# A change to a kernel

A Trainium2 kernel in raw Bass. Each change is traced through the code before it is run; then its result is given, and at the end why.

## The inputs

From the reference program:

~~~python
kernel_name = 'mk_metaformer_d2_conv_nchw1024_r4_eab985'
~~~

The reference program's inputs, by name, type and shape:

~~~text
x: float32 [4, 256, 24, 24]
L0_conv_global_token: float32 [1, 1, 64]
L0_conv_in_proj_w: float32 [256, 64]
L0_conv_conv_w: float32 [128, 4]
L0_conv_conv_b: float32 [128]
L0_conv_x_proj_w: float32 [36, 128]
L0_conv_dt_proj_w: float32 [128, 4]
L0_conv_dt_proj_b: float32 [128]
L0_conv_A_log: float32 [128, 16]
L0_conv_D: float32 [128]
L0_conv_out_proj_w: float32 [64, 128]
L0_ffn_router_w: float32 [8, 256]
L0_ffn_w_gate: float32 [8, 256, 512]
L0_ffn_w_up: float32 [8, 256, 512]
L0_ffn_w_down: float32 [8, 512, 256]
L0_ffn_sg: float32 [256, 512]
L0_ffn_su: float32 [256, 512]
L0_ffn_sd: float32 [512, 256]
L1_conv_global_token: float32 [1, 1, 64]
L1_conv_in_proj_w: float32 [256, 64]
L1_conv_conv_w: float32 [128, 4]
L1_conv_conv_b: float32 [128]
L1_conv_x_proj_w: float32 [36, 128]
L1_conv_dt_proj_w: float32 [128, 4]
L1_conv_dt_proj_b: float32 [128]
L1_conv_A_log: float32 [128, 16]
L1_conv_D: float32 [128]
L1_conv_out_proj_w: float32 [64, 128]
L1_ffn_router_w: float32 [8, 256]
L1_ffn_w1: float32 [8, 256, 1024]
L1_ffn_b1: float32 [8, 1024]
L1_ffn_w2: float32 [8, 1024, 256]
L1_ffn_b2: float32 [8, 256]
~~~

## The kernel

This version passes the check below. Parts that the changes do not touch are left out, as marked.

~~~python
from contextlib import ExitStack
import concourse.bass as bass
from concourse import mybir
F32 = mybir.dt.float32
I32 = mybir.dt.int32
U32 = mybir.dt.uint32
ALU = mybir.AluOpType
ACT = mybir.ActivationFunctionType
AX_X = mybir.AxisListType.X
P = 128
B, C, H, W = 4, 256, 24, 24
HW = H * W
TT = 96
ROWS = TT // W
TPB = HW // TT
NT = B * TPB
R = 2
DM, DI, DS, DC, DR = C // 4, 128, 16, 4, 4
LSEQ = HW * R * R + 1
BANK = 512
CPB = 5
NCH = B * CPB
TC = 462
PAD = DC - 1
LPAD = PAD + CPB * TC
CW = TC + PAD
NG, DG = 4, 32
NM, NS = 4, 4
ITEMS = NG * NM
REP_ROWS = 2 * NG + 2 * NM
UBUFS = 4
BANKS = 5
STATE_BANK = [i % BANKS for i in range(ITEMS - 1)] + [2]
STATE_GAP = [min(n for n in range(1, ITEMS) if STATE_BANK[i - n] == STATE_BANK[i]) for i in range(ITEMS)]
AT_SILU, AT_EXP, AT_ONE, AT_LN, AT_BC, AT_DT, AT_R, AT_LR = 9, 12, 14, 15, 15, 8, 15, 15
START = 6
NE, TOPK = 8, (2, 1)
F0, F1 = 512, 1024
FC0, FC1 = F0 // P, F1 // P
STILES = B * HW // P
MAXT = B * HW // P
RTILES = TOPK[0] * B * HW // P + NE
SLOTS0 = (STILES + RTILES) * P
CAP = -(-3 * B * HW // (2 * NE))
CT = 108
CTILES = CAP // CT
assert CTILES * CT == CAP and RTILES % 2 == 0 and STILES % 2 == 0 and B * HW % P == 0
assert NE * CAP + B * HW <= SLOTS0
assert NS * DG == P and CPB * TC >= LSEQ and NG * DG == DI and NM * NS == DS and TC <= BANK
def memory(nc, ctx, phase, used):
    def sb(name, shape, dt=F32):
        return ctx.enter_context(nc.sbuf_tensor(f"{phase}_{name}", shape, dt))
    def ps(name, shape, dt=F32):
        return ctx.enter_context(nc.psum_tensor(f"{phase}_{name}", shape, dt))
    def sem(name):
        used.append(nc.alloc_semaphore(f"{phase}_{name}"))
        return used[-1]
    return sb, ps, sem
def phase_setup(nc, a, g):
    with ExitStack() as ctx:
        sb, ps, sem = memory(nc, ctx, "setup", g["used"])
        xc = sb("xc", [P, B * 2, HW])
        raw = [{n: sb(f"raw{l}_{n}", s) for n, s in (
            ("winT", [P, DI]), ("cw", [P, 2, DI]), ("alog", [P, ITEMS]),
# ... lines 65 to 77 left out
        def _(sp):
            for b in range(B):
# ... lines 80 to 97 left out
            routed = g["xs"][B * HW:SLOTS0, :].rearrange("(n p r) c -> n p (r c)", p=P, r=4)
# ... lines 99 to 102 left out
        def _(pool):
# ... lines 104 to 116 left out
            for k in range(NG):
                pool.tensor_copy(g["sel"][:, k, DG * k:DG * k + DG], g["fold"][:, :]).then_inc(sel_ready, 1)
        @block.tensor
        def _(pe):
            pe.wait_ge(ident_ready, 1)
            pe.wait_ge(x_loaded, 16 * B)
            for t in range(NT):
                if t >= 4:
                    pe.wait_ge(t_copied, t - 3)
                b, j = divmod(t, TPB)
# ... lines 127 to 135 left out
        def _(act):
            act.wait_ge(w_loaded, 16 * 2 * NW)
            for l in range(2):
                nc.scalar.activation(g["mamba"][l]["acol"][:, :], raw[l]["alog"][:, :], ACT.Exp).then_inc(exp_ready, 1)
                act.wait_ge(fold_multiplied, l + 1)
                nc.scalar.activation(g["mamba"][l]["wdt"][:, :], wp[:, l, 0:DI], ACT.Copy).then_inc(act_copied, 1)
        @block.vector
        def _(dve):
            for t in range(NT):
                dve.wait_ge(x_turned, t + 1)
                nc.vector.tensor_copy(g["T"][:, t, :], tp[0:TT, t % 4, 0:C]).then_inc(t_copied, 1)
            dve.wait_ge(w_loaded, 16 * 2 * NW)
            for l in range(2):
                dve.wait_ge(exp_ready, l + 1)
                m = g["mamba"][l]
                nc.vector.tensor_scalar(m["acol"][:, :], m["acol"][:, :], -1.0, None, ALU.mult).then_inc(vec_steps, 1)
                nc.vector.tensor_scalar(m["diag"][:, :], g["ident"][:, :], m["vec"][:, 2:3], None, ALU.mult).then_inc(vec_steps, 1)
                for pair in range(2):
                    nc.vector.tensor_tensor(m["wu"][:, pair, :], raw[l]["winT"][:, :], raw[l]["cw"][:, pair, :],
                                            ALU.mult).then_inc(vec_steps, 1)
def layernorm_stats(nc, dve, T, stats, mv, steps):
    for t in range(NT):
        nc.vector.bn_stats(stats[:, t, :], T[:, t, :]).then_inc(steps, 1)
    dve.wait_ge(steps, NT)
    for t in range(NT):
        nc.vector.bn_aggr(mv[:, t, :], stats[:, t, :]).then_inc(steps, 1)
def phase_sequence(nc, a, g, l):
    with ExitStack() as ctx:
        sb, ps, sem = memory(nc, ctx, f"seq{l}", g["used"])
        T = g["T"]
        stats, mv = sb("stats", [TT, NT, 6]), sb("mv", [TT, NT, 2])
        vare, rstd, mhalf = sb("vare", [TT, NT]), sb("rstd", [TT, NT]), sb("mhalf", [TT, NT])
        tn = sb("tn", [TT, 2, C])
        sq = sb("sq", [DM, B + 1, LPAD])
        token = sb("token", [DM, 1])
        tp = ps("tp", [DM, 2, 512])
        stat_steps, vare_ready, half_ready, rstd_ready = sem("stat_steps"), sem("vare_ready"), sem("half_ready"), sem("rstd_ready")
# ... lines 173 to 176 left out
        def _(pool):
            pool.memset(mhalf[:, :], -0.5).then_inc(half_ready, 1)
            pool.memset(sq[:, 0:B, 0:PAD], 0.0).then_inc(padded, 1)
            pool.memset(sq[:, 0:B, PAD + LSEQ:LPAD], 0.0).then_inc(padded, 1)
            pool.memset(sq[:, B, 0:CW], 0.0).then_inc(padded, 1)
            pool.wait_ge(token_loaded, 16)
            pool.tensor_copy(sq[:, 0:B, PAD:PAD + 1], token[:, :].unsqueeze(1).broadcast_to([DM, B, 1])).then_inc(padded, 1)
            pool.wait_ge(half_ready, 1)
            pool.wait_ge(vare_ready, 1)
            pool.tensor_tensor(rstd[:, :], vare[:, :], mhalf[:, :], ALU.pow).then_inc(rstd_ready, 1)
        @block.vector
        def _(dve):
            layernorm_stats(nc, dve, T, stats, mv, stat_steps)
            dve.wait_ge(stat_steps, 2 * NT)
            nc.vector.tensor_scalar(vare[:, :], mv[:, :, 1], 1e-6, None, ALU.add).then_inc(vare_ready, 1)
            dve.wait_ge(rstd_ready, 1)
            for t in range(NT):
                if t >= 2:
                    dve.wait_ge(turned, t - 1)
                nc.vector.tensor_scalar(tn[:, t % 2, :], T[:, t, :], mv[:, t, 0:1], rstd[:, t:t + 1],
                                        ALU.subtract, ALU.mult).then_inc(tn_ready, 1)
        @block.tensor
        def _(pe):
            for t in range(NT):
# ... lines 201 to 203 left out
                planes = tn[:, t % 2, :].rearrange("p (c q) -> p q c", q=R * R)
                for q in range(R * R):
                    mm = nc.tensor.transpose(tp[:, t % 2, q * TT:(q + 1) * TT], planes[:, q, :], g["ident"][0:TT, 0:TT])
                mm.then_inc(turned, 1)
        @block.scalar
        def _(act):
            for t in range(NT):
                b, j = divmod(t, TPB)
                act.wait_ge(turned, t + 1)
                at = PAD + 1 + j * TT * R * R
                dst = sq[:, b, at:at + TT * R * R].rearrange("c (h i w q) -> c i h w q", h=ROWS, i=R, w=W, q=R)
                src = tp[:, t % 2, 0:TT * R * R].rearrange("c (i q h w) -> c i h w q", i=R, q=R, h=ROWS, w=W)
                for i in range(R):
                    nc.scalar.activation(dst[:, i], src[:, i], ACT.Copy).then_inc(placed, 1)
        @block.sync
        def _(sp):
            sp.dma_start(token[:, :], a[f"L{l}_token"]).then_inc(token_loaded, 16)
            sp.wait_ge(padded, 4)
            for k in range(NCH, NCH + 3):
                sp.dma_start(g["seq"][k], sq[:, B, 0:CW]).then_inc(stored, 16)
            for b in range(B):
                sp.wait_ge(placed, 2 * TPB * (b + 1))
                for c in range(CPB):
                    sp.dma_start(g["seq"][CPB * b + c], sq[:, b, c * TC:c * TC + CW]).then_inc(stored, 16)
            sp.wait_ge(stored, 16 * (NCH + 3))
def phase_mamba(nc, a, g, l):
    with ExitStack() as ctx:
        sb, ps, sem = memory(nc, ctx, f"mamba{l}", g["used"])
        T, m, sel = g["T"], g["mamba"][l], g["sel"]
        xs = sb("xs", [P, CW - 1])
        u, sz = sb("u", [P, UBUFS, TC]), sb("sz", [P, UBUFS, TC])
        ab, ex, w1, ln, rx = sb("ab", [P, TC]), sb("ex", [P, TC]), sb("w1", [P, TC]), sb("ln", [P, TC]), sb("rx", [P, TC])
        rr, lr = sb("rr", [P, TC]), sb("lr", [P, TC])
        dd = sb("dd", [P, 2, TC])
        bc = sb("bc", [2 * DS, TC])
        rep = sb("rep", [P, 2 * REP_ROWS, TC])
        dbu, hc = sb("dbu", [P, 4, TC]), sb("hc", [P, 4, TC])
# ... lines 241 to 257 stand in the diff
            if isinstance(k, int):
                return tile[:, k % UBUFS, :]
            return tile[:, bass.ds(eng.snap(k % UBUFS), 1), :]
        @block.sync
        def _(sp):
            def load_xs(k):
                for s in range(2):
                    src = g["seq"][bass.ds(k, 1), :, s:s + CW - 1].rearrange("o c n -> (o c) n")
                    sp.dma_start(xs[s * DM:(s + 1) * DM, :], src).then_inc(xs_loaded, 16)
            def half(k):
                return k % 2 if isinstance(k, int) else sp.snap(k % 2)
# ... lines 269 to 275 stand in the diff
            def replicate(k):
                at = half(k)
                scr = g["scr"][bass.ds(at, 1), :, :]
                row = at * REP_ROWS if isinstance(k, int) else sp.snap(k % 2 * REP_ROWS)
                sp.wait_ge(scratch_stored, 32 * (k + 1))
                for s in range(NS):
                    src = scr[:, 0:2 * P, :].rearrange("o (w d) n -> d (o w) n", d=DG)
                    sp.dma_start(rep[s * DG:(s + 1) * DG, bass.ds(row, 2 * NG), :], src).then_inc(rep_loaded, 16)
                    src = scr[:, 2 * P:2 * P + 2 * DS, :].rearrange("o (w s) n -> s (o w) n", s=NS)[s:s + 1]
                    sp.dma_start(rep[s * DG:(s + 1) * DG, bass.ds(row + 2 * NG, 2 * NM), :],
                                 src.broadcast_to([DG, 2 * NM, TC])).then_inc(rep_loaded, 16)
            replicas = sp.alloc_register(f"replicas{l}")
            load_xs(0)
            for k in range(2):
                sp.wait_ge(front_mm, START + MMS * k + MM_Z)
# ... lines 291 to 294 left out
            with sp.Fori(0, NCH) as k:
                sp.reg_mul(replicas, k, 16 * REPS)
                sp.reg_add(replicas, replicas, 16 * REPS)
                replicas_before = sp.snap(replicas)
                items_before = START + ITEMS * k
# ... lines 300 to 304 left out
                sp.wait_ge(front_mm, START + MMS * (k + 2) + MM_Z)
                load_xs(k + 3)
                store(k + 2)
            sp.wait_ge(rep_loaded, 16 * REPS * (NCH + 1))
            sp.wait_ge(scratch_stored, 32 * (NCH + 2))
            sp.wait_ge(xs_loaded, 32 * (NCH + 3))
        @block.tensor
        def _(pe):
            for s in (front_mm, hc_summed, projected):
                pe.sem_inc(s, START)
            def prep_u(k):
                pe.wait_ge(xs_loaded, 32 * (k + 1))
                pe.wait_ge(front_act, START + ACTS * k)
                nc.tensor.matmul(front[:, 0, 0:TC], m["wu"][:, 0, :], xs[:, 0:TC], start=True, stop=False)
                nc.tensor.matmul(front[:, 0, 0:TC], m["wu"][:, 1, :], xs[:, 2:2 + TC],
                                 start=False, stop=True).then_inc(front_mm, 1)
            def prep_z(k):
                nc.tensor.matmul(front[:, 1, 0:TC], m["wz"][:, :], xs[:, 2:2 + TC],
                                 start=True, stop=True).then_inc(front_mm, 1)
            def prep_dt(k):
                pe.wait_ge(front_act, START + ACTS * k + A_Z)
                nc.tensor.matmul(front[:, 0, 0:TC], m["wdt"][:, :], chunk_of(pe, u, k),
                                 start=True, stop=True).then_inc(front_mm, 1)
            def prep_bc(k):
                nc.tensor.matmul(front[0:2 * DS, 1, 0:TC], m["wbc"][:, :], chunk_of(pe, u, k),
                                 start=True, stop=True).then_inc(front_mm, 1)
# ... lines 331 to 335 left out
            with pe.Fori(0, NCH) as k:
                pe.wait_ge(y_ready, START + k)
                nc.tensor.matmul(ysum[:, 0:TC], m["diag"][:, :], chunk_of(pe, u, k), start=True, stop=False)
                for i in range(ITEMS):
                    pe.wait_ge(hc_ready, START + ITEMS * k + i + 1)
                    nc.tensor.matmul(ysum[:, 0:TC], sel[:, i // NM, :], hc[:, i % 4, :],
                                     start=False, stop=(i == ITEMS - 1)).then_inc(hc_summed, 1)
                    if i == 0:
                        prep_u(k + 2)
                    if i == 1:
                        prep_z(k + 2)
                    if i == AT_DT:
                        prep_dt(k + 2)
                    if i == AT_DT + 1:
                        prep_bc(k + 2)
# ... lines 351 to 358 stand in the diff
                    mm = nc.tensor.matmul(out[:, q, :], yp[:, b % 2, q, j * TT:(j + 1) * TT], m["wout"][:, :],
                                          start=True, stop=True, skip_group_check=True)
                mm.then_inc(projected, 1)
        def planes(b, i):
            at = b * CPB * TC + 1
            src = y[:, at:at + HW * R * R].rearrange("d (h i w q) -> d i q h w", h=H, i=R, w=W, q=R)[:, i]
            return src, yp[:, b % 2, R * i:R * i + R, :].rearrange("d q (h w) -> d q h w", h=H)
        @block.scalar
        def _(act):
            act.sem_inc(front_act, START)
            act.sem_inc(decay_ready, START)
            at = act.alloc_register(f"act_row{l}")
            conv_b, dt_b = m["vec"][:, 0:1], m["vec"][:, 1:2]
            def out_of(tile, k):
                if isinstance(k, int):
                    return tile[:, k % UBUFS, :]
                act.reg_add(at, act.snap(k % UBUFS), 0)
                return tile[:, bass.ds(act.snap(at), 1), :]
            def prep_silu(k):
                act.wait_ge(front_mm, START + MMS * k + MM_Z)
                act.wait_ge(y_ready, START + k - UBUFS + 1)
                nc.scalar.activation(out_of(u, k), front[:, 0, 0:TC], ACT.Silu, bias=conv_b).then_inc(front_act, 1)
# ... lines 381 to 387 stand in the diff
                nc.scalar.activation(ex[:, :], ab[:, :], ACT.Exp, scale=-1.0).then_inc(front_act, 1)
            def prep_one(k):
                act.wait_ge(front_act, START + ACTS * k + A_EXP)
                nc.scalar.activation(w1[:, :], ex[:, :], ACT.Copy, bias=1.0).then_inc(front_act, 1)
            def prep_ln(k):
                nc.scalar.activation(ln[:, :], ex[:, :], ACT.Ln, bias=1.0).then_inc(front_act, 1)
            def prep_bc(k):
                act.wait_ge(front_mm, START + MMS * k + MM_BC)
                if not (isinstance(k, int) and k == 0):
                    act.wait_ge(scratch_stored, 32 * k)
                nc.scalar.activation(bc[:, :], front[0:2 * DS, 1, 0:TC], ACT.Copy).then_inc(front_act, 1)
# ... lines 399 to 404 left out
            with act.Fori(0, NCH // 2) as pair:
                for par in range(2):
                    k = pair * 2 + par
                    act.wait_ge(rep_loaded, 16 * REPS * (k + 1))
                    for i in range(ITEMS):
                        act.wait_ge(carry_done, START + ITEMS * k + i - STATE_GAP[i] + 1)
                        nc.scalar.activation(state[:, STATE_BANK[i], 0:TC], rep[:, par * REP_ROWS + i // NM, :], ACT.Exp,
                                             scale=m["acol"][:, i:i + 1]).then_inc(decay_ready, 1)
                        if i == AT_SILU:
                            prep_silu(k + 2)
                        if i == AT_EXP:
                            prep_exp(k + 2)
                        if i == AT_ONE:
                            prep_one(k + 2)
                        if i == AT_LN:
                            prep_ln(k + 2)
                        if i == AT_BC:
                            prep_bc(k + 2)
            for b in range(B):
# ... lines 424 to 474 stand in the diff
                with dve.Fori(0, CPB) as c:
                    k = dve.snap(b * CPB + c)
                    dve.wait_ge(carry_zeroed, b + 1)
                    dve.wait_ge(rep_loaded, 16 * REPS * (k + 1))
                    c_rows = dve.snap(k % 2 * REP_ROWS)
                    def read_out(i):
                        dve.wait_ge(scan_done, START + ITEMS * k + i + 1)
                        dve.wait_ge(hc_summed, START + ITEMS * k + i - 3)
                        nc.vector.tensor_tensor(hc[:, i % 4, :], state[:, STATE_BANK[i], 0:TC],
                                                rep[:, bass.ds(c_rows + 3 * NG + i % NM, 1), :],
                                                ALU.mult).then_inc(hc_ready, 1)
                        nc.vector.tensor_copy(carry[:, i:i + 1], state[:, STATE_BANK[i], TC - 1:TC]).then_inc(carry_done, 1)
                    for i in range(ITEMS):
                        n = START + ITEMS * k + i
                        dve.wait_ge(decay_ready, n + 1)
                        dve.wait_ge(dbu_ready, n + 1)
                        bank = state[:, STATE_BANK[i], 0:TC]
                        nc.vector.tensor_tensor_scan(bank, bank, dbu[:, i % 4, :],
# ... lines 493 to 517 stand in the diff
        wr = sb("wr", [P, 2, NE])
        lg, best, which = sb("lg", [TT, NT, NE]), sb("best", [TT, NT, NE]), sb("which", [TT, NT, NE], U32)
        whichf = sb("whichf", [TT, 2, NT])
        eid = sb("eid", [TT, NE, NT])
        one = sb("one", [TT, 2, NE, NT])
        both, picked = sb("both", [TT, NE, NT]), sb("picked", [TT, NE, NT])
        before, ones = sb("before", [TT, TT]), sb("ones", [TT, TT])
        tot, cum, prev = sb("tot", [TT, NE, NT]), sb("cum", [TT, NE * NT]), sb("prev", [TT, NE, NT])
        pos, count = sb("pos", [TT, NE, NT]), sb("count", [TT, NE])
        steps128, over = sb("steps128", [TT, NE, MAXT]), sb("over", [TT, NE, MAXT])
        tiles, ends, first = sb("tiles", [TT, NE]), sb("ends", [TT, NE]), sb("first", [TT, NE])
        slotf, kept = sb("slotf", [TT, 2, NT]), sb("kept", [TT, NT])
        token, base = sb("token", [TT, NT]), sb("base", [TT, NT])
        tile_id, passed, owner = sb("tile_id", [1, RTILES, NE]), sb("passed", [1, RTILES, NE]), sb("owner", [1, RTILES])
# ... lines 532 to 538 stand in the diff
        straight = sem("straight")
        block = ctx.enter_context(nc.Block())
        @block.sync
        def _(sp):
            sp.dma_start(wr[:, :, :], a[f"L{l}_wrT"].rearrange("(k p) e -> p k e", p=P)).then_inc(wr_loaded, 16)
            prefetch(sp)
            if l == 0:
                for t in range(NT):
                    sp.wait_ge(xn_ready, t + 1)
                    sp.dma_start(g["xs"][t * TT:(t + 1) * TT, :], xn[:, t, :]).then_inc(straight, 16)
                sp.wait_ge(straight, 16 * NT)
        @block.gpsimd
        def _(pool):
# ... lines 552 to 565 left out
            pool.wait_ge(vare_ready, 1)
            pool.tensor_tensor(rstd[:, :], vare[:, :], mhalf[:, :], ALU.pow).then_inc(rstd_ready, 1)
# ... lines 568 to 592 left out
        def _(act):
            for t in range(NT):
# ... lines 595 to 597 left out
                nc.scalar.activation(xT[:, t % 2, :], tp[:, t % 2, 0:2 * TT], ACT.Copy).then_inc(xT_ready, 1)
            act.wait_ge(exp_asked, 1)
            if l == 0:
                nc.scalar.activation(ee[:, :, 0], dif[:, :, 0], ACT.Exp).then_inc(exp_ready, 1)
            else:
                nc.scalar.activation(ee[:, :, :], dif[:, :, :], ACT.Exp).then_inc(exp_ready, 1)
        @block.vector
        def _(dve):
            done = [0]
            def then(ins):
                done[0] += 1
                ins.then_inc(steps, 1)
# ... lines 610 to 617 stand in the diff
                nc.vector.tensor_scalar(xn[:, t, :], T[:, t, :], mv[:, t, 0:1], rstd[:, t:t + 1],
                                        ALU.subtract, ALU.mult).then_inc(xn_ready, 1)
            dve.wait_ge(scored, NT)
            then(nc.vector.tensor_copy(lg[:, :, :], lgp[:, 0:NT * NE].rearrange("p (t e) -> p t e", t=NT)))
# ... lines 622 to 636 stand in the diff
                then(nc.vector.tensor_tensor(dif[:, :, :], lg[:, :, :], best[:, :, 0:1].broadcast_to([TT, NT, NE]), ALU.subtract))
            dve.sem_inc(exp_asked, 1)
            dve.wait_ge(consts, 8)
            for c in range(top):
                then(nc.vector.tensor_copy(whichf[:, c, :], which[:, :, c]))
                then(nc.vector.tensor_tensor(one[:, c, :, :], over_tiles(whichf[:, c, :]), eid[:, :, :], ALU.is_equal))
            if top == 2:
                nc.vector.tensor_tensor(both[:, :, :], one[:, 0, :, :], one[:, 1, :, :], ALU.add).then_inc(one_ready, 1)
            else:
                nc.vector.tensor_copy(both[:, :, :], one[:, 0, :, :]).then_inc(one_ready, 1)
            dve.wait_ge(exp_ready, 1)
            if l == 0:
                then(nc.vector.tensor_scalar(den[:, :], ee[:, :, 0], 1.0, None, ALU.add))
                then(nc.vector.reciprocal(g["share"][:, 0, :], den[:, :]))
                then(nc.vector.tensor_tensor(g["share"][:, 1, :], g["share"][:, 0, :], ee[:, :, 0], ALU.mult))
            else:
                then(nc.vector.tensor_reduce(den[:, :], ee[:, :, :], AX_X, ALU.add))
# ... lines 654 to 658 left out
            then(nc.vector.tensor_tensor_scan(prev[:, :, :].rearrange("p e t -> p (e t)"), flat, cum[:, :], 0.0, ALU.add, ALU.add))
            then(nc.vector.tensor_tensor(prev[:, :, :], prev[:, :, :], tot[:, :, :], ALU.subtract))
            then(nc.vector.tensor_copy(first[:, :], prev[:, :, 0]))
            then(nc.vector.tensor_tensor(prev[:, :, :], prev[:, :, :], first[:, :].unsqueeze(2).broadcast_to([TT, NE, NT]), ALU.subtract))
            then(nc.vector.tensor_tensor(count[:, :], prev[:, :, NT - 1], tot[:, :, NT - 1], ALU.add))
            then(nc.vector.tensor_tensor(pos[:, :, :], prev[:, :, :], rank_ps[:, 0:NE * NT].rearrange("p (e t) -> p e t", e=NE), ALU.add))
            if l == 0:
                then(nc.vector.tensor_tensor(over[:, :, :], count[:, :].unsqueeze(2).broadcast_to([TT, NE, MAXT]), steps128[:, :, :], ALU.is_gt))
                then(nc.vector.tensor_reduce(tiles[:, :], over[:, :, :], AX_X, ALU.add))
                then(nc.vector.tensor_tensor_scan(ends[:, :], tiles[:, :], cum[:, 0:NE], 0.0, ALU.add, ALU.add))
                then(nc.vector.tensor_tensor(first[:, :], ends[:, :], tiles[:, :], ALU.subtract))
                then(nc.vector.tensor_scalar(first[:, :], first[:, :], float(P), float(B * HW), ALU.mult, ALU.add))
                then(nc.vector.tensor_tensor(pos[:, :, :], pos[:, :, :], first[:, :].unsqueeze(2).broadcast_to([TT, NE, NT]), ALU.add))
                then(nc.vector.tensor_tensor(passed[:, :, :], ends[0:1, :].unsqueeze(1).broadcast_to([1, RTILES, NE]), tile_id[:, :, :], ALU.is_le))
                then(nc.vector.tensor_reduce(owner[:, :], passed[:, :, :], AX_X, ALU.add))
# ... lines 674 to 677 left out
            for c in range(top):
                then(nc.vector.tensor_tensor(picked[:, :, :], one[:, c, :, :], pos[:, :, :], ALU.mult))
                then(nc.vector.tensor_reduce(slotf[:, c, :], picked[:, :, :].rearrange("p e t -> p t e"), AX_X, ALU.add))
            if l == 0:
                nc.vector.tensor_copy(g["slot"][:, :, :], slotf[:, :, :]).then_inc(slots_ready, 1)
            else:
                then(nc.vector.tensor_scalar(kept[:, :], slotf[:, 0, :], float(CAP), None, ALU.is_lt))
                then(nc.vector.tensor_tensor(g["share"][:, 0, :], prob[:, :], kept[:, :], ALU.mult))
                then(nc.vector.tensor_scalar(base[:, :], whichf[:, 0, :], float(CAP), None, ALU.mult))
                then(nc.vector.tensor_tensor(slotf[:, 0, :], slotf[:, 0, :], base[:, :], ALU.add))
                then(nc.vector.tensor_scalar(token[:, :], token[:, :], float(NE * CAP), None, ALU.add))
                then(nc.vector.tensor_tensor(slotf[:, 0, :], slotf[:, 0, :], token[:, :], ALU.subtract))
                then(nc.vector.tensor_tensor(slotf[:, 0, :], slotf[:, 0, :], kept[:, :], ALU.mult))
                then(nc.vector.tensor_tensor(slotf[:, 0, :], slotf[:, 0, :], token[:, :], ALU.add))
                then(nc.vector.tensor_scalar(slotf[:, 1, :], slotf[:, 0, :], float(NE * CAP - 1), None, ALU.min))
                nc.vector.tensor_copy(g["slot"][:, :, :], slotf[:, :, :]).then_inc(slots_ready, 1)
def scatter(nc, pool, g, top, sent):
    for t in range(NT):
        for c in range(top):
            pool.indirect_dma_start(out=g["xs"][:, :], out_offset=bass.IndirectOffsetOnAxis(ap=g["slot"][:, c, t:t + 1], axis=0),
                                    in_=g["xn"][:, t, :], in_offset=None).then_inc(sent, 16)
def weights0(nc, a, g, ctx):
    sb, ps, sem = memory(nc, ctx, "weights0", g["used"])
# ... lines 701 to 703 left out
    def load(sp, e, w_g, w_u, w_d, done):
        for which, src in ((0, w_g), (1, w_u)):
            sp.dma_start(w["gu"][:, e, which, :, :], src.rearrange("(k p) f -> p k f", p=P)).then_inc(done, 16)
        sp.dma_start(w["d"][:, e, :, :], w_d.rearrange("(f p) c -> p f c", p=P)).then_inc(done, 16)
# ... lines 708 to 712 left out
def phase_experts0(nc, a, g, w):
    with ExitStack() as ctx:
        sb, ps, sem = memory(nc, ctx, "experts0", g["used"])
# ... lines 716 to 726 left out
        TILES, LOADS = STILES + RTILES, 3
# ... lines 728 to 733 left out
        def _(sp):
            def load_x(t):
                n, par, _ = t
                if not isinstance(n, int) or n > 1:
                    sp.wait_ge(turned, START + n - 1)
                sp.dma_start(xs[:, par, :], g["xs"][bass.ds(n * P, P), :]).then_inc(x_loaded[par], 16)
            def store(t):
                n, par, _ = t
                sp.wait_ge(eo_ready, START + n + 1)
                sp.dma_start(g["eo"][bass.ds(n * P, P), :], eo[:, par, :]).then_inc(stored[par], 16)
# ... lines 744 to 765 left out
        def _(pe):
            for s in (turned, h_turned, down_done):
                pe.sem_inc(s, START)
            def owner(t):
                return pe.value_load(g["owner"][0:1, bass.ds(t[0], 1)], min_val=0, max_val=NE)
# ... lines 771 to 777 left out
            def widen(t, between):
# ... lines 779 to 782 left out
                for which, bank, done in ((0, gate, gate_done), (1, up, up_done)):
                    for k in range(2):
                        mm = nc.tensor.matmul(bank[:, par, :], xT[:, par, k * P:(k + 1) * P],
                                              wgu[:, bass.ds(e, 1), which, k, :], start=(k == 0), stop=(k == 1))
                    mm.then_inc(done, 1)
# ... lines 788 to 796 left out
            def narrow(t):
# ... lines 798 to 801 left out
                for f in range(FC0):
                    mm = nc.tensor.matmul(down[:, par, 0:C], hT[:, par, f * P:(f + 1) * P],
                                          wd[:, bass.ds(e, 1), f, :], start=(f == 0), stop=(f == FC0 - 1))
# ... lines 805 to 820 left out
            last = TILES // 2 - 1
            widen(tile(last, 1), lambda: turn_h(tile(last, 0)))
            narrow(tile(last, 0))
            turn_h(tile(last, 1))
            narrow(tile(last, 1))
        @block.scalar
        def _(act):
            for s in (xT_ready, hT_ready, eo_ready):
                act.sem_inc(s, START)
            def copy_x(t):
                n, par, _ = t
                act.wait_ge(turned, START + n + 1)
                if not (isinstance(n, int) and n < 2):
                    act.wait_ge(up_done, n - 1)
                nc.scalar.activation(xT[:, par, :], tp[:, 0:C], ACT.Copy).then_inc(xT_ready, 1)
# ... lines 836 to 840 left out
            def copy_h(t):
# ... lines 842 to 844 left out
                nc.scalar.activation(hT[:, par, :], htp[:, :], ACT.Copy).then_inc(hT_ready, 1)
            def copy_out(t):
                n, par, m = t
                if not (isinstance(m, int) and m == 0):
                    act.wait_ge(stored[par], 16 * m)
                act.wait_ge(down_done, START + n + 1)
                nc.scalar.activation(eo[:, par, :], down[:, par, 0:C], ACT.Copy).then_inc(eo_ready, 1)
# ... lines 852 to 863 left out
            last = TILES // 2 - 1
            silu(tile(last, 1))
            for off in (0, 1):
                copy_h(tile(last, off))
                copy_out(tile(last, off))
        @block.vector
        def _(dve):
            dve.sem_inc(h_ready, START)
            with dve.Fori(0, TILES // 2) as i:
                for off in range(2):
# ... lines 874 to 877 left out
                    nc.vector.tensor_tensor(h[:, par, :], sg[:, par, :], up[:, par, :], ALU.mult).then_inc(h_ready, 1)
def weights1(nc, a, g, ctx):
    sb, ps, sem = memory(nc, ctx, "weights1", g["used"])
    w = {"1": sb("w1", [P, 2, 2, F1]), "2": sb("w2", [P, 2, FC1, C]),
         "b1": sb("b1", [P, NE, FC1]), "b2": sb("b2", [CT, NE, C]),
         "bias_loaded": sem("bias_loaded"), "loaded": [sem("w_loaded0"), sem("w_loaded1")]}
    def load(sp, e, par):
        one = a["L1_w1"][bass.ds(e, 1), :, :].rearrange("o (k p) f -> p (o k) f", p=P)
        sp.dma_start(w["1"][:, par, :, :], one).then_inc(w["loaded"][par], 16)
        two = a["L1_w2"][bass.ds(e, 1), :, :].rearrange("o (f p) c -> p (o f) c", p=P)
# ... lines 888 to 895 left out
def phase_experts1(nc, a, g, w):
    with ExitStack() as ctx:
        sb, ps, sem = memory(nc, ctx, "experts1", g["used"])
        ident = g["ident"]
        w1, w2, b1, b2, w_loaded, bias_loaded = (w[n] for n in ("1", "2", "b1", "b2", "loaded", "bias_loaded"))
# ... lines 901 to 917 left out
        def _(sp):
            def load_x(e, par):
                rows = g["xs"][bass.ds(e * CAP, CAP), :].rearrange("(i p) c -> p i c", p=CT)
# ... lines 921 to 931 left out
        def _(pe):
            for s in (turned, down_done):
                pe.sem_inc(s, START)
# ... lines 935 to 942 left out
            def body(e, par, m, last):
                pe.wait_ge(w_loaded[par], 32 * (m + 1))
                pe.wait_ge(xT_ready, START + 2 * (e + 1))
                for f in range(FC1):
                    pe.wait_ge(hT_ready, START + FC1 * e + f - 1)
                    for k in range(2):
                        mm = nc.tensor.matmul(hid[:, f % 2, 0:CAP], w1[:, par, k, f * P:(f + 1) * P], xT[:, par, k, :],
                                              start=(k == 0), stop=(k == 1))
                    mm.then_inc(hid_done, 1)
                if not last:
# ... lines 953 to 963 left out
        def _(act):
            act.sem_inc(hT_ready, START)
            act.wait_ge(bias_loaded, 32)
            def body(e, par, m, last):
                act.wait_ge(down_done, START + CTILES * e)
                for f in range(FC1):
                    bias = b1[:, e, f:f + 1] if isinstance(e, int) else b1[:, bass.ds(e, 1), f:f + 1]
# ... lines 971 to 975 left out
        def _(dve):
            for s in (xT_ready, eo_ready):
                dve.sem_inc(s, START)
# ... lines 979 to 983 left out
            def body(e, par, m, last):
                if not last:
                    copy_x(e + 1, 1 - par)
                if not (isinstance(m, int) and m == 0):
                    dve.wait_ge(stored[par], 16 * m)
                for i in range(CTILES):
                    bias = b2[:, e, :] if isinstance(e, int) else b2[:, bass.ds(e, 1), :].rearrange("p o c -> p (o c)")
                    dve.wait_ge(down_done, START + CTILES * e + i + 1)
                    nc.vector.tensor_tensor(eo[:, par, i, :], down[0:CT, i % 2, 0:C], bias, ALU.add).then_inc(eo_ready, 1)
# ... lines 993 to 995 left out
        def _(pool):
            def body(e, par, m, last):
                rows = e * CAP if isinstance(e, int) else pool.snap(e * CAP)
                pool.wait_ge(eo_ready, START + CTILES * (e + 1))
                pool.dma_start(g["eo"][bass.ds(rows, CAP), :].rearrange("(i p) c -> p i c", p=CT),
# ... lines 1001 to 1005 left out
def phase_combine(nc, a, g, l):
    top, shared = TOPK[l], l == 0
    NB = 4
    with ExitStack() as ctx:
        sb, ps, sem = memory(nc, ctx, f"combine{l}", g["used"])
        T = g["T"]
# ... lines 1012 to 1015 left out
        added, part_ready, summed = sem("added"), sem("part_ready"), sem("summed")
        block = ctx.enter_context(nc.Block())
        @block.gpsimd
        def _(pool):
            for t in range(NT):
                if t >= NB:
                    pool.wait_ge(added, t - NB + 1)
                for c in range(top):
                    if t >= NB:
                        pool.wait_ge(fetched[c][t % NB], 16 * (t // NB))
                    at = g["slot"][:, c if shared else 1, t:t + 1]
                    pool.indirect_dma_start(out=rows[:, t % NB, c, :], out_offset=None, in_=g["eo"][:, :],
                                            in_offset=bass.IndirectOffsetOnAxis(ap=at, axis=0)).then_inc(fetched[c][t % NB], 16)
        @block.sync
        def _(sp):
            if shared:
                for t in range(NT):
                    if t >= NB:
                        sp.wait_ge(added, t - NB + 1)
                    sp.dma_start(srow[:, t % NB, :], g["eo"][t * TT:(t + 1) * TT, :]).then_inc(s_fetched[t % NB], 16)
        @block.vector
        def _(dve):
            for t in range(NT):
                times = 16 * (t // NB + 1)
                src = T[:, t, :]
                for c in range(top):
                    last = c == top - 1
# ... lines 1043 to 1045 left out
                    dst = T[:, t, :] if last else part[:, t % NB, :]
                    ins = nc.vector.scalar_tensor_tensor(out=dst, in0=rows[:, t % NB, c, :], scalar=g["share"][:, c, t:t + 1],
                                                         in1=src, op0=ALU.mult, op1=ALU.add)
                    if not last:
                        ins.then_inc(part_ready, 1)
                        src = part[:, t % NB, :]
                    elif not shared:
                        ins.then_inc(added, 1)
                if shared:
# ... lines 1055 to 1057 left out
                    nc.vector.tensor_tensor(T[:, t, :], T[:, t, :], srow[:, t % NB, :], ALU.add).then_inc(added, 1)
def phase_output(nc, a, g):
    with ExitStack() as ctx:
        sb, ps, sem = memory(nc, ctx, "output", g["used"])
        yc = sb("yc", [P, B * 2, HW])
# ... lines 1063 to 1066 left out
        def _(pe):
            for t in range(NT):
                if t >= 4:
                    pe.wait_ge(copied, t - 3)
                for k in range(2):
                    mm = nc.tensor.transpose(tp[:, t % 4, k * TT:(k + 1) * TT], g["T"][:, t, k * P:(k + 1) * P],
# ... lines 1073 to 1075 left out
        def _(dve):
            for t in range(NT):
                b, j = divmod(t, TPB)
# ... lines 1079 to 1081 left out
        def _(sp):
            for b in range(B):
                sp.wait_ge(copied, TPB * (b + 1))
                sp.dma_start(a["out"][b].rearrange("(k p) h w -> p k (h w)", p=P),
                             yc[:, 2 * b:2 * b + 2, :]).then_inc(stored, 16)
            sp.wait_ge(stored, 16 * B)
def build(nc, a):
    with ExitStack() as ctx:
        sb, ps, sem = memory(nc, ctx, "all", [])
        g = {"used": [], "T": sb("T", [TT, NT, C]), "ident": sb("ident", [P, P]), "fold": sb("fold", [P, DG]),
             "sel": sb("sel", [P, NG, P]), "mamba": []}
        for l in range(2):
            g["mamba"].append({n: sb(f"m{l}_{n}", s) for n, s in (
                ("wu", [P, 2, DI]), ("wz", [P, DI]), ("wdt", [P, DI]), ("wbc", [P, 2 * DS]),
                ("wout", [P, DM]), ("vec", [P, 3]), ("diag", [P, DI]), ("acol", [P, ITEMS]))})
        g["seq"] = nc.dram_tensor("seq_scratch", (NCH + 3, DM, CW), F32, kind="Internal").ap()
        g["scr"] = nc.dram_tensor("rep_scratch", (2, 2 * P + 2 * DS, TC), F32, kind="Internal").ap()
        g["xs"] = nc.dram_tensor("slot_rows", (SLOTS0, C), F32, kind="Internal").ap()
# ... lines 1100 to 1105 stand in the diff
            phase_sequence(nc, a, g, l)
            phase_mamba(nc, a, g, l)
            with ExitStack() as ffn:
                weights, phase_experts = ((weights0, phase_experts0), (weights1, phase_experts1))[l]
                g["xn"] = ffn.enter_context(nc.sbuf_tensor(f"xn{l}", [TT, NT, C], F32))
                w, prefetch = weights(nc, a, g, ffn)
                phase_route(nc, a, g, l, prefetch)
                phase_experts(nc, a, g, w)
            phase_combine(nc, a, g, l)
            if l == 0:
                nc.clear_and_free_semaphores(g["used"])
# ... lines 1117 to 1119 left out
def layout(inputs):
# ... lines 1121 to 1123 left out
    for l in range(2):
        c = lambda n: i[f"L{l}_conv_{n}"]
        out[f"L{l}_winT"] = c("in_proj_w").T
        out[f"L{l}_cwT"] = c("conv_w").T
        out[f"L{l}_alog"] = c("A_log").reshape(NG, DG, NM, NS).transpose(3, 1, 0, 2).reshape(P, ITEMS)
        out[f"L{l}_xpw"] = c("x_proj_w")
        out[f"L{l}_xpT"] = c("x_proj_w").T
        out[f"L{l}_dtwT"] = c("dt_proj_w").T
        out[f"L{l}_woT"] = c("out_proj_w").T
        out[f"L{l}_vec"] = np.stack([c("conv_b"), c("dt_proj_b"), c("D")], axis=1)
        out[f"L{l}_token"] = c("global_token").reshape(DM, 1)
        out[f"L{l}_wrT"] = i[f"L{l}_ffn_router_w"].T
# ... lines 1136 to 1140 left out
def kernel(**inputs):
# ... lines 1142 to 1147 left out
    a["out"] = nc.dram_tensor("out_0_dram", (B, C, H, W), F32, kind="ExternalOutput").ap()
# ... lines 1149 to 1151 left out
~~~

## The check

Each version is built for the chip and then run in the instruction-level simulator with its race detector on. The run must end, and the outputs must be finite and agree with the reference within bounds. A version can fail by a data race, a semaphore race, a deadlock, NaN or inf, wrong values, a read of memory that it has not written, or a refusal by the build. The simulator fills memory that was never written with NaN and refuses most reads of bytes that still belong to an earlier tile. The race detector takes semaphore waits and drains, with what follows from them, as order. Queue order serves between TensorE's matmuls and transposes, except in the row-tile case below; on another engine it does not order a compute instruction's write after an earlier compute instruction's read, whatever the distance. It also counts as data races, when nothing orders them, two engines on one PSUM bank and 32-partition quadrant, reads included; two matmuls from different row tiles of one tiling mode into one bank and quadrant; and two Pool instructions in which different Q7 cores both read or both write the same 16 partitions, the cores being counted from each operand's start partition. A wait on an engine's compute instruction covers its earlier compute instructions. Most reads of SBUF or PSUM bytes last written under another tensor's name are refused, padding included.

## Change 1, to the kernel above

~~~diff
--- before.py
+++ after.py
@@ -241,17 +241,18 @@
         carry = sb("carry", [P, ITEMS])
         y = sb("y", [P, NCH * TC])
         yp = sb("yp", [P, 2, R * R, HW])
+        stats = sb("stats", [TT, NT, 6])
         state = ps("state", [P, BANKS, BANK])
         ysum, front = ps("ysum", [P, BANK]), ps("front", [P, 2, BANK])
         xs_loaded, scratch_stored, rep_loaded = sem("xs_loaded"), sem("scratch_stored"), sem("rep_loaded")
-        front_mm, front_act, front_dve = sem("front_mm"), sem("front_act"), sem("front_dve")
+        front_mm, front_act, front_dve, front_pool = sem("front_mm"), sem("front_act"), sem("front_dve"), sem("front_pool")
         decay_ready, dbu_ready, scan_done, carry_done = sem("decay_ready"), sem("dbu_ready"), sem("scan_done"), sem("carry_done")
         hc_ready, hc_summed, carry_zeroed = sem("hc_ready"), sem("hc_summed"), sem("carry_zeroed")
         y_ready, projected, added = sem("y_ready"), sem("projected"), sem("added")
-        unshuffled = [sem("unshuffled0"), sem("unshuffled1")]
+        unshuffled, stat_steps = sem("unshuffled"), sem("stat_steps")
         MM_U, MM_Z, MM_DT, MM_BC, MMS = 1, 2, 3, 4, 4
         A_U, A_Z, A_ABS, A_RELU, A_EXP, A_ONE, A_LN, A_BC, ACTS = 1, 2, 3, 4, 5, 6, 7, 8, 8
-        D_R, D_LR, D_DT, D_DTU, DVES = 1, 2, 3, 4, 4
+        G_LR, G_DT, G_DTU, POOLS = 1, 2, 3, 3
         REPS = 2 * NS
         block = ctx.enter_context(nc.Block())
         def chunk_of(eng, tile, k):
@@ -269,7 +270,7 @@
             def store(k):
                 at = half(k)
                 scr = g["scr"][bass.ds(at, 1), :, :]
-                sp.wait_ge(front_dve, START + DVES * k + D_DTU)
+                sp.wait_ge(front_pool, START + POOLS * k + G_DTU)
                 sp.dma_start(scr[:, 0:2 * P, :].rearrange("o (w p) n -> p (o w) n", p=P), dd[:, :, :]).then_inc(scratch_stored, 16)
                 sp.wait_ge(front_act, START + ACTS * k + A_BC)
                 sp.dma_start(scr[:, 2 * P:2 * P + 2 * DS, :].rearrange("o w n -> (o w) n"), bc[:, :]).then_inc(scratch_stored, 16)
@@ -351,8 +352,7 @@
             pe.wait_ge(front_act, START + ACTS * (NCH + 2))
             for t in range(NT):
                 b, j = divmod(t, TPB)
-                for i in range(R):
-                    pe.wait_ge(unshuffled[i], b + 1)
+                pe.wait_ge(unshuffled, R * (b + 1))
                 pe.wait_ge(added, START + t - 1)
                 out = front[0:TT, t % 2, 0:C].rearrange("p (c q) -> p q c", q=R * R)
                 for q in range(R * R):
@@ -381,7 +381,7 @@
                 nc.scalar.activation(out_of(sz, k), front[:, 1, 0:TC], ACT.Silu).then_inc(front_act, 1)
             def prep_exp(k):
                 act.wait_ge(front_mm, START + MMS * k + MM_DT)
-                act.wait_ge(front_dve, START + DVES * k)
+                act.wait_ge(front_pool, START + POOLS * k)
                 nc.scalar.activation(ab[:, :], front[:, 0, 0:TC], ACT.Abs, bias=dt_b).then_inc(front_act, 1)
                 nc.scalar.activation(rx[:, :], front[:, 0, 0:TC], ACT.Relu, bias=dt_b).then_inc(front_act, 1)
                 act.wait_ge(front_act, START + ACTS * k + A_ABS)
@@ -424,51 +424,53 @@
                 act.wait_ge(y_ready, START + NCH)
                 if b >= 2:
                     act.wait_ge(projected, START + TPB * (b - 1))
-                src, dst = planes(b, 0)
-                nc.scalar.activation(dst, src, ACT.Copy).then_inc(unshuffled[0], 1)
+                for i in range(R):
+                    src, dst = planes(b, i)
+                    nc.scalar.activation(dst, src, ACT.Copy).then_inc(unshuffled, 1)
         @block.gpsimd
         def _(pool):
             pool.sem_inc(dbu_ready, START)
+            pool.sem_inc(front_pool, START)
+            at = pool.alloc_register(f"pool_row{l}")
+            def prep(k):
+                done = START + POOLS * k
+                pool.wait_ge(front_act, START + ACTS * k + A_LN)
+                pool.wait_ge(front_dve, START + k + 1)
+                pool.tensor_tensor(lr[:, :], ln[:, :], rr[:, :], ALU.subtract).then_inc(front_pool, 1)
+                if not (isinstance(k, int) and k == 0):
+                    pool.wait_ge(scratch_stored, 32 * k)
+                pool.wait_ge(front_pool, done + G_LR)
+                pool.tensor_tensor(dd[:, 0, :], lr[:, :], rx[:, :], ALU.add).then_inc(front_pool, 1)
+                pool.wait_ge(front_pool, done + G_DT)
+                if isinstance(k, int):
+                    u_k = u[:, k % UBUFS, :]
+                else:
+                    pool.reg_add(at, pool.snap(k % UBUFS), 0)
+                    u_k = u[:, bass.ds(pool.snap(at), 1), :]
+                pool.tensor_tensor(dd[:, 1, :], dd[:, 0, :], u_k, ALU.mult).then_inc(front_pool, 1)
+            for k in range(2):
+                prep(k)
             with pool.Fori(0, NCH // 2) as pair:
                 for par in range(2):
                     k = pair * 2 + par
-                    at = par * REP_ROWS
+                    first = par * REP_ROWS
                     pool.wait_ge(rep_loaded, 16 * REPS * (k + 1))
                     for i in range(ITEMS):
                         pool.wait_ge(scan_done, START + ITEMS * k + i - 3)
-                        pool.tensor_tensor(dbu[:, i % 4, :], rep[:, at + NG + i // NM, :], rep[:, at + 2 * NG + i % NM, :],
+                        pool.tensor_tensor(dbu[:, i % 4, :], rep[:, first + NG + i // NM, :], rep[:, first + 2 * NG + i % NM, :],
                                            ALU.mult).then_inc(dbu_ready, 1)
-            for b in range(B):
-                pool.wait_ge(y_ready, START + NCH)
-                if b >= 2:
-                    pool.wait_ge(projected, START + TPB * (b - 1))
-                src, dst = planes(b, 1)
-                pool.tensor_copy(dst, src).then_inc(unshuffled[1], 1)
+                    prep(k + 2)
         @block.vector
         def _(dve):
             for s in (scan_done, carry_done, hc_ready, front_dve, y_ready, added):
                 dve.sem_inc(s, START)
-            def prep(k, step):
-                done = START + DVES * k
-                if step == D_R:
-                    dve.wait_ge(front_act, START + ACTS * k + A_ONE)
-                    nc.vector.scalar_tensor_tensor(out=rr[:, :], in0=w1[:, :], scalar=1.0, in1=ex[:, :],
-                                                   op0=ALU.subtract, op1=ALU.subtract).then_inc(front_dve, 1)
-                if step == D_LR:
-                    dve.wait_ge(front_act, START + ACTS * k + A_LN)
-                    dve.wait_ge(front_dve, done + D_R)
-                    nc.vector.tensor_tensor(lr[:, :], ln[:, :], rr[:, :], ALU.subtract).then_inc(front_dve, 1)
-                if step == D_DT:
-                    if not (isinstance(k, int) and k == 0):
-                        dve.wait_ge(scratch_stored, 32 * k)
-                    dve.wait_ge(front_dve, done + D_LR)
-                    nc.vector.tensor_tensor(dd[:, 0, :], lr[:, :], rx[:, :], ALU.add).then_inc(front_dve, 1)
-                if step == D_DTU:
-                    dve.wait_ge(front_dve, done + D_DT)
-                    nc.vector.tensor_tensor(dd[:, 1, :], dd[:, 0, :], chunk_of(dve, u, k), ALU.mult).then_inc(front_dve, 1)
+            def prep(k):
+                dve.wait_ge(front_act, START + ACTS * k + A_ONE)
+                dve.wait_ge(front_pool, START + POOLS * k)
+                nc.vector.scalar_tensor_tensor(out=rr[:, :], in0=w1[:, :], scalar=1.0, in1=ex[:, :],
+                                               op0=ALU.subtract, op1=ALU.subtract).then_inc(front_dve, 1)
             for k in range(2):
-                for step in (D_R, D_LR, D_DT, D_DTU):
-                    prep(k, step)
+                prep(k)
             with dve.Fori(0, B) as b:
                 dve.wait_ge(scan_done, START + ITEMS * CPB * b)
                 nc.vector.memset(carry[:, :], 0.0).then_inc(carry_zeroed, 1)
@@ -493,25 +495,31 @@
                                                      carry[:, i:i + 1], ALU.mult, ALU.add).then_inc(scan_done, 1)
                         if i > 0:
                             read_out(i - 1)
-                        if i == AT_R:
-                            prep(k + 2, D_R)
-                        if i == AT_LR:
-                            prep(k + 2, D_LR)
                     read_out(ITEMS - 1)
-                    prep(k + 2, D_DT)
-                    prep(k + 2, D_DTU)
+                    prep(k + 2)
                     dve.wait_ge(hc_summed, START + ITEMS * (k + 1))
                     nc.vector.tensor_tensor(y[:, bass.ds(k * TC, TC)], ysum[:, 0:TC], chunk_of(dve, sz, k),
                                             ALU.mult).then_inc(y_ready, 1)
             for t in range(NT):
                 dve.wait_ge(projected, START + t + 1)
                 nc.vector.tensor_tensor(T[:, t, :], T[:, t, :], front[0:TT, t % 2, 0:C], ALU.add).then_inc(added, 1)
+                if t >= 1:
+                    dve.wait_ge(added, START + t)
+                    nc.vector.bn_stats(stats[:, t - 1, :], T[:, t - 1, :]).then_inc(stat_steps, 1)
+                if t >= 2:
+                    dve.wait_ge(stat_steps, 2 * t - 3)
+                    nc.vector.bn_aggr(g["mv"][:, t - 2, :], stats[:, t - 2, :]).then_inc(stat_steps, 1)
+            dve.wait_ge(added, START + NT)
+            nc.vector.bn_stats(stats[:, NT - 1, :], T[:, NT - 1, :]).then_inc(stat_steps, 1)
+            dve.wait_ge(stat_steps, 2 * NT - 2)
+            for t in (NT - 2, NT - 1):
+                nc.vector.bn_aggr(g["mv"][:, t, :], stats[:, t, :]).then_inc(stat_steps, 1)
 def phase_route(nc, a, g, l, prefetch):
     top = TOPK[l]
     with ExitStack() as ctx:
         sb, ps, sem = memory(nc, ctx, f"route{l}", g["used"])
         T, ident = g["T"], g["ident"]
-        stats, mv = sb("stats", [TT, NT, 6]), sb("mv", [TT, NT, 2])
+        mv = g["mv"]
         vare, rstd, mhalf = sb("vare", [TT, NT]), sb("rstd", [TT, NT]), sb("mhalf", [TT, NT])
         xn = g["xn"]
         xT = sb("xT", [P, 2, 2 * TT])
@@ -532,7 +540,7 @@
         dif, ee, den, prob = sb("dif", [TT, NT, NE]), sb("ee", [TT, NT, NE]), sb("den", [TT, NT]), sb("prob", [TT, NT])
         tp, lgp = ps("tp", [P, 2, BANK]), ps("lgp", [TT, BANK])
         rank_ps, tot_ps = ps("rank", [TT, BANK]), ps("tot_ps", [TT, BANK])
-        stat_steps, vare_ready, rstd_ready = sem("stat_steps"), sem("vare_ready"), sem("rstd_ready")
+        top_steps, vare_ready, rstd_ready = sem("top_steps"), sem("vare_ready"), sem("rstd_ready")
         xn_ready, turned, xT_ready, scored = sem("xn_ready"), sem("turned"), sem("xT_ready"), sem("scored")
         consts, wr_loaded, one_ready, counted = sem("consts"), sem("wr_loaded"), sem("one_ready"), sem("counted")
         steps, exp_asked, exp_ready, slots_ready = sem("steps"), sem("exp_asked"), sem("exp_ready"), sem("slots_ready")
@@ -610,8 +618,6 @@
                 dve.wait_ge(steps, done[0])
             def over_tiles(x):
                 return x.unsqueeze(1).broadcast_to([TT, NE, NT])
-            layernorm_stats(nc, dve, T, stats, mv, stat_steps)
-            dve.wait_ge(stat_steps, 2 * NT)
             nc.vector.tensor_scalar(vare[:, :], mv[:, :, 1], 1e-5, None, ALU.add).then_inc(vare_ready, 1)
             dve.wait_ge(rstd_ready, 1)
             for t in range(NT):
@@ -622,15 +628,15 @@
             for t in range(NT):
                 last = nc.vector.max(best[:, t, :], lg[:, t, :])
                 if t < NT - 1:
-                    last.then_inc(stat_steps, 1)
+                    last.then_inc(top_steps, 1)
             then(last)
-            dve.wait_ge(stat_steps, 3 * NT - 1)
+            dve.wait_ge(top_steps, NT - 1)
             for t in range(NT):
                 last = nc.vector.max_index(which[:, t, :], best[:, t, :], lg[:, t, :])
                 if t < NT - 1:
-                    last.then_inc(stat_steps, 1)
+                    last.then_inc(top_steps, 1)
             then(last)
-            dve.wait_ge(stat_steps, 4 * NT - 2)
+            dve.wait_ge(top_steps, 2 * NT - 2)
             if l == 0:
                 then(nc.vector.tensor_tensor(dif[:, :, 0], best[:, :, 1], best[:, :, 0], ALU.subtract))
             else:
@@ -1100,6 +1106,7 @@
         g["eo"] = nc.dram_tensor("expert_rows", (SLOTS0, C), F32, kind="Internal").ap()
         g["slot"] = sb("slot", [TT, 2, NT], I32)
         g["share"] = sb("share", [TT, 2, NT])
+        g["mv"] = sb("mv", [TT, NT, 2])
         g["owner"] = sb("owner", [1, STILES + RTILES], I32)
         phase_setup(nc, a, g)
         for l in range(2):
~~~

### Trace

1. The diff, hunk by hunk.
 - Mamba declarations: adds `stats` [96,24,6] and semaphores `front_pool`, `stat_steps`. `unshuffled` becomes one semaphore, and G_LR, G_DT, G_DTU = 1, 2, 3 with POOLS = 3 replace the D_ constants.
 - `store`: waits `front_pool` in place of `front_dve`.
 - PE: one wait on `unshuffled`, R*(b+1).
 - ACT: `prep_exp` waits `front_pool`, and both `planes` copies are on ACT.
 - Pool: takes `lr`, `dd[0]`, `dd[1]`, and loses its unshuffle.
 - DVE: `prep` is only `rr`, after `read_out(ITEMS - 1)`. The tail adds bn_stats and bn_aggr into `g["mv"]`.
 - Route: drops `layernorm_stats` and its wait, reads `g["mv"]`, and renames the steps semaphore to `top_steps`.
 - Build: adds `g["mv"]`.

2. Space. The additions are 576 B in the mamba phase and 192 B throughout. The mamba phase sums to about 199,200 B per partition (34,128 global plus 165,072), against about 208 KiB usable by the Trainium skill's SBUF page. It fits. Route shrinks.

3. Pool operands. `lr`, `ln`, `rr`, `rx`, `dd` and `u` are all SBUF fp32, and every one starts at partition 0, so each Q7 core keeps its own partitions. No PSUM is touched. The `at` register of Pool no longer clashes with the loop, which now uses `first`.

4. Is each value in the chain written before Pool reads it? For k=0, Pool waits `front_act` 6+7=13 and `front_dve` 7. DVE writes `rr` after `front_act` 12 and `front_pool` 6. Then `lr` gives 7, `dd[0]` waits 7 and gives 8, and `dd[1]` waits 8 and gives 9. `store(0)` waits 9. The u slot was written at A_U, below the awaited A_LN. Each read follows its writer.

5. Are the chain's buffers reused safely? For k=5, DVE rewrites `rr` after `front_pool` 21, which is all of Pool's prep(4). `dd` is rewritten after `scratch_stored` 160, so store(4) is done, and it had waited for G_DTU. `lr` was read by `dd[0]` of prep(4), which Pool itself awaited at G_DT. ACT overwrites `ab`, `rx` and then `ex`, `w1`, `ln` after `front_pool` 21. Pool's `lr` had waited for DVE's `rr`, so the DVE reads of `ex` and `w1` follow transitively. u slot k%4 is rewritten by `prep_silu(k+4)` after y(k), which needed dbu, the replicas and the store of chunk k. These close.

6. Can the new placement deadlock? At the end of chunk k, Pool's prep(k+2) needs ACT's item 15 of chunk k, DVE's `rr` after read_out(15), and stores 0..k+1. ACT's items need only `carry_done` of earlier items. DVE's prep needs prep(k+1) on Pool, from the end of chunk k-1. Pool's prep(k+2) is not needed for any dbu of chunk k. The last trip is prep(21), matching 22 chunks of `front_act`. For the prologue, prep(1) needs `scratch_stored` 32 from store(0), which needs chunk 0 only. The ACT prologue order is left out. No cycle appears in the printed lines.

7. Unshuffle. ACT adds 2 per batch and PE waits 2, 4, 6, 8. For b=2, `projected` 6+6 frees yp slot 0. The bytes and reads are the same as before.

8. Tail statistics. `stat_steps` counts stats0=1, stats1=2, aggr0=3, stats2=4, aggr1=5. At t=2 the wait is 1, at t=3 it is 3 (stats1 is 2), and at t=23 it is 43, leaving only stats22 uncovered. After the loop stats23 brings 46, and 2*24-2=46 is awaited, so aggr22 and aggr23 are covered. Each bn_stats of T[t-1] waits `added` 6+t, exactly that add. Does route read `mv` too early, having lost its 2*NT wait? The block ends between. The earlier version's last T add was likewise read across that boundary with no further wait, so the same boundary carries both.

9. Route. 23 increments from max meet `NT - 1`, and 23 more from max_index meet 46. The last of each goes through `then`. Closed.

10. What went with the removed DVE block? Its D_DTU step contained `dve.wait_ge(front_dve, done + D_DT)`. The D_DT instruction stood after `read_out(ITEMS - 1)`, so that wait also covered the earlier `nc.vector.tensor_copy(carry[:, i:i + 1], ...)` for i=15. Does any remaining wait cover that copy before `nc.vector.memset(carry[:, :], 0.0)` of the next batch?

11. Run the end of batch 0, k=4. DVE issues the scan of item 15, then read_out(14), then read_out(15): the hc product (`hc_ready` 6+80=86), then the copy into carry[:,15] (`carry_done` 86). prep(6) waits `front_act` 6+48+6=60 and `front_pool` 6+18=24. The latter is Pool's prep(5), finished at the end of chunk 3, so it says nothing of this copy. `rr` is issued. DVE then waits `hc_summed` 86. PE's sixteenth matmul waited `hc_ready` 86, which covers the product, issued just before the copy, and not the copy. The y product follows.

12. For b=1 the only wait is `dve.wait_ge(scan_done, START + ITEMS * CPB * b)`, 86, raised by scan 15, which also precedes the copy. The memset then writes carry[:,0:16]. The copy into column 15 and the memset of column 15 are two writes on DVE, and no wait implies the first is complete. `rr` (`front_dve`) and y (`y_ready`) come after the copy, but DVE waits on neither. ACT's item 2 of chunk 5 does wait `carry_done` 86, but nothing from it reaches DVE before the memset. Inside a batch the matter closes: scan 15 of the next chunk waits for decay, which follows ACT's item 2.

13. Does queue order serve? The check grants it to TensorE and otherwise takes waits and drains as order. The Trainium skill's vector page says the pipeline flush between DVE instructions is not a data-visibility fence. It does not say whether two writes in one queue are ordered, so some doubt stays. A drain in the loop edge is not shown either.

14. Weighing. The new chain, counts and statistics hold. The fault left is the pair of unordered writes to carry[:,15] at each batch boundary, met on every schedule at b=1 if the detector treats writes on one queue like the rest. The values would probably still be right, so the forecast is a data race, with the one-queue write pair as the reason for doubt.

Verdict before the run: it fails with a data race (chance of passing: 40 in 100).

### Result

The version failed with a data race.

~~~text
RaceCondition: Single-core race (core 0)
WRITE(mamba0_carry) without proper synchronization with prior op WRITE(mamba0_carry) which is DVE instruction #356, but this WRITE is only synchronized with DVE instructions through #355.
Prior Instruction I-1953 : DVE TensorCopy out=[dt.float32@mamba0_carry_set+15:[[16, 128], [1, 1]]] in=[dt.float32@mamba0_state_set+1485:[[2560, 128], [1, 1]]]  update:S[mamba0_carry_done]++1
Current Instruction I-1746 : DVE Memset wait:S[mamba0_scan_done]>=R[DVE_tmp_1743] out=[dt.float32@mamba0_carry_set:[[16, 128], [1, 16]]] mode=Const constant=0  update:S[mamba0_carry_zeroed]++1
~~~

## Trying a fix

Steps 10 to 12 found it: DVE #356 (I-1953) is the `TensorCopy` into `mamba0_carry` column 15. The `Memset` I-1746, waiting on `scan_done`, is ordered only through #355. The memset is made to await that copy's own `carry_done` count.

~~~diff
--- before.py
+++ after.py
@@ -473,5 +473,5 @@
                 prep(k)
             with dve.Fori(0, B) as b:
-                dve.wait_ge(scan_done, START + ITEMS * CPB * b)
+                dve.wait_ge(carry_done, START + ITEMS * CPB * b)
                 nc.vector.memset(carry[:, :], 0.0).then_inc(carry_zeroed, 1)
                 with dve.Fori(0, CPB) as c:
~~~

`carry_done` starts at 6 and gains 16 per chunk, so b=0 passes at 6 and b=1 awaits 86, the copy for item 15 of k=4. That copy follows scan 15, so its earlier reads stay covered. Every awaited increment is already queued on DVE, so no deadlock is added. The tail statistics, with waits that leave a newer increment outstanding, and the later phases did not get their turn in the failed run; they remain the risk. Chance of passing: 88 in 100.

The patched version passed the check.

The run confirms that waiting for `carry_done` orders the memset behind the copy, and that the tail statistics and later phases pass too; the patched version was not run on a chip. The patch cures the fault. It gives up no part of the change: the memset only waits for the last copy into `carry`, in place of scan 15. The printed lines show no second place to mend.

## Why change 1 failed

The deciding rule, that two writes to the same bytes on the DVE queue need order from a wait or a drain, or from what follows from one, comes from the check's terms and the message.

Before the change, `prep(k, D_DT)` and `prep(k, D_DTU)` followed `read_out(ITEMS - 1)`, and D_DTU's wait on D_DT covered every DVE instruction ahead of D_DT, the copy of item 15 included.

Harm on a chip is unclear (not run): the Trainium skill's vector page denies that the flush is a visibility fence, but says one intervening DVE op removes its measured stale read, and two stand here, `rr` and y.

The trace in hindsight. The forecast was right, by the real cause. Steps 10 to 12 decided it.

Step 6 is false in "ACT's items need only `carry_done` of earlier items". The same loop also waits `rep_loaded` at 16 * REPS * (k + 1), and `prep_exp` between the items waits `front_pool` at START + 3(k + 2). Its finding of no cycle fits the pass of the patched version.

The result settles step 13's doubt: queue order on DVE does not serve the check for two writes, and no hidden drain stood in the loop edge. Step 6's unseen ACT prologue stayed a left-out line. The trace named no second fault, and the patched version showed none.

To carry over. When work moves off an engine, list the earlier instructions that each removed wait also covered, and check that each later access that conflicts with one of them, here a write on the same engine at the outer-loop boundary, is still ordered after it by a wait, by a drain or by what follows from one.
